# A change to a kernel

A Trainium2 kernel in raw Bass. Each change is traced through the code before it is run; then its result is given, and at the end why.

## The inputs

From the reference program:

~~~python
kernel_name = 'mk_seq_preln_d1_jaxref_r8_6383b8'
~~~

The reference program's inputs, by name, type and shape:

~~~text
L0_attn_x: float32 [8, 512, 128]
L0_attn_Wq: float32 [128, 128]
L0_attn_bq: float32 [128]
L0_attn_Wk: float32 [128, 128]
L0_attn_bk: float32 [128]
L0_attn_Wv: float32 [128, 128]
L0_attn_bv: float32 [128]
L0_attn_q_scale: float32 [8]
L0_attn_q_bias: float32 [8]
L0_attn_k_scale: float32 [8]
L0_attn_k_bias: float32 [8]
L0_attn_v_scale: float32 [8]
L0_attn_v_bias: float32 [8]
L0_attn_Wo: float32 [128, 128]
L0_attn_bo: float32 [128]
L0_ffn_w_gate: int32 [384, 128]
L0_ffn_w_up: int32 [384, 128]
L0_ffn_w_down: int32 [128, 384]
~~~

## The kernel

This version passes the check below. Parts that the changes do not touch are left out, as marked.

~~~python
import numpy as np
import concourse.bass as bass
from concourse import mybir
from contextlib import ExitStack
F32 = mybir.dt.float32
F16 = mybir.dt.float16
I32 = mybir.dt.int32
ALU = mybir.AluOpType
ACT = mybir.ActivationFunctionType
AX = mybir.AxisListType
B, S, D = 8, 512, 128
NH, HD = 16, 8
HID = 384
P = 128
NT = S // P
NF = HID // P
NG = 4
NU = NG * NT
STRIP = 32
HC = HD + 1
NO = 2
SLOTS = 4
SHIFT_SLOT = SLOTS - 1
SHIFT_UNITS = (2.0 ** 15, 2.0 ** 5, 1.0)
SHIFTS = len(SHIFT_UNITS)
LN_EPS, HEAD_EPS = 1e-5, 1e-6
W_SCALE = float(np.float32(1.0 / 127.0))
SCORE_BOUND = 60.0
RSQRT_SEED = float(0x5F3759DF)
UNIT = float(1 << 23)
BIAS = 127
TOP = 13
BOTH_EXPO = 2.0 * (2 * TOP + BIAS)
PLACES = [[(0, 0, 1, 2), (1, 0, 2, 2)], [(0, 2, 1, 1), (1, 1, 1, 1)]]
WARM_UP = 18
WARM_AGAIN = 12
STACK_DMAS = 2
PART_DMAS = sum(len(p) for p in PLACES)
SIDE = {0: ["a_v"], 1: ["a_rq"], 2: ["b_OT1", "a_rk"], 3: ["e_xT", "b_onT"], 4: ["b_Wo"], 5: ["e_q"], 6: ["e_k"],
        7: ["b_x2T"], 8: ["b_g0"], 9: ["b_u0"], 10: ["b_g1", "c_OT0"], 11: ["b_u1"],
        12: ["b_g2"], 13: ["b_u2"], 14: ["b_d0"], 15: ["b_d1"]}
BANK = {"a_v": 1, "a_rq": 2, "b_OT1": 0, "a_rk": 1, "e_xT": 0, "b_onT": 2, "b_Wo": 1, "e_q": 2, "e_k": 0, "b_x2T": 1,
        "b_g0": 2, "b_u0": 0, "b_g1": 1, "c_OT0": 2, "b_u1": 0, "b_g2": 1, "b_u2": 2, "b_d0": 0}
FIRST_SIDE = {1: ["f_xT"], 2: ["f_q"], 3: ["f_k"], 4: ["a_v"], 6: ["e_xT"], 8: ["a_rq"], 9: ["a_rk", "e_q"], 10: ["e_k"],
              11: ["c_OT0"]}
BANK.update({"f_xT": 0, "f_q": 2, "f_k": 0})
SECOND_HALVES = {"b_d1": "b_d0"}
PHASES = {"first": "face", "loop": "abce", "near": "abc", "last": "bc"}
TURNS_AHEAD = {"e": 2, "f": 1, "a": 1, "c": 0, "b": -1}
PROLOGUE = [("e_xT", -2), ("e_q", -2), ("e_k", -2), ("a_v", -1), ("a_rq", -1), ("a_rk", -1)]
def slots_of(phase):
    return FIRST_SIDE if phase == "first" else SIDE
def pieces_of(phase):
    return [p for u in range(NU) for p in slots_of(phase).get(u, [])
            if p[0] in PHASES[phase] and p not in SECOND_HALVES]
def sequence_of(piece, i):
    return i + TURNS_AHEAD[piece[0]]
def occupants_before(phase, i, piece):
    def same_bank(p):
        return BANK[p] == BANK[piece]
    own = [p for p in pieces_of(phase) if same_bank(p)]
    k = own.index(piece)
    if k:
        return [(own[k - 1], sequence_of(own[k - 1], i))]
    if phase == "first":
        p, turn = [(p, turn) for p, turn in PROLOGUE if same_bank(p)][-1]
        return [(p, sequence_of(p, turn))]
    lasts = {[p for p in pieces_of(ph) if same_bank(p)][-1]
             for ph in {"loop": ["first", "loop"], "near": ["loop"], "last": ["near"]}[phase]}
    return [(p, sequence_of(p, i - 1)) for p in sorted(lasts)]
def occupant_in_prologue(k):
    piece = PROLOGUE[k][0]
    same = [(p, turn) for p, turn in PROLOGUE[:k] if BANK[p] == BANK[piece]]
    return [(p, sequence_of(p, turn)) for p, turn in same[-1:]]
def at_least(eng, sem, value):
    if not (isinstance(value, int) and value <= 0):
        eng.wait_ge(sem, value)
def wait_apart(eng, sem, value, passed):
    at_least(eng, sem, value)
    eng.sem_inc(passed, 1)
def build(nc, x_d, Wq_d, bq_d, Wk_d, bk_d, Wv_d, bv_d, qs_d, qb_d, ks_d, kb_d, vs_d, vb_d, Wo_d, bo_d,
          wg_d, wu_d, wd_d, parts_d, out_d):
    ctx = ExitStack()
    with ctx:
        def sb(name, shape, dt=F32):
            return ctx.enter_context(nc.sbuf_tensor(name, shape, dt))
        def ps(name, shape, dt=F32):
            return ctx.enter_context(nc.psum_tensor(name, shape, dt))
        def sem(name):
            return ctx.enter_context(nc.semaphore(name))
        ident = sb("ident", [P, P])
# ... lines 92 to 107 left out
        wgT = sb("wgT", [P, NF, P])
        wuT = sb("wuT", [P, NF, P])
# ... lines 110 to 159 left out
        osb = sb("osb", [P, S])
        rinv = sb("rinv", [P, 2, NT, NG])
        on = sb("on", [P, NT, D])
# ... lines 163 to 173 left out
        x2n = sb("x2n", [P, NT, D])
        x2T = sb("x2T", [P, S])
# ... lines 176 to 179 left out
        scores = ps("scores", [P, 4, S])
        oacc = ps("oacc", [P, S])
        side = ps("side", [P, 3, S])
# ... lines 183 to 200 left out
        out_stored = sem("out_stored")
# ... lines 202 to 256 left out
        on_done = sem("on_done")
        mx_filled = sem("mx_filled")
        mx_taken = sem("mx_taken")
        mxT_filled = sem("mxT_filled")
        mx_part_done = sem("mx_part_done")
        mx_rest_done = sem("mx_rest_done")
        onT_filled = sem("onT_filled")
        onT_done = sem("onT_done")
        xbo_done = sem("xbo_done")
        Wo_filled = sem("Wo_filled")
        x2_done = sem("x2_done")
        stats2_done = sem("stats2_done")
        mv2_done = sem("mv2_done")
        ve2_done = sem("ve2_done")
        rs2_done = sem("rs2_done")
        x2n_done = sem("x2n_done")
        x2T_filled = sem("x2T_filled")
        x2T_done = sem("x2T_done")
        g_filled = sem("g_filled")
        u_filled = sem("u_filled")
        tanh_done = sem("tanh_done")
        ga_done = sem("ga_done")
        h_done = sem("h_done")
        d_filled = sem("d_filled")
        y_done = sem("y_done")
        read_out = {"xT": (xnT_done, 1, 0), "q": (qkc_done, 2, 0), "k": (qkc_done, 2, 1), "v": (vc_done, 1, 0),
                    "rq": (qkf_done, 2, 0), "rk": (qkf_done, 2, 1),
                    "onT": (onT_done, 1, 0), "Wo": (x2_done, 1, 0), "x2T": (x2T_done, 1, 0), "d0": (y_done, 1, 0)}
        read_out.update({f"OT{o}": (on_done, NO, o) for o in range(NO)})
        read_out.update({f"g{j}": (ga_done, NF, j) for j in range(NF)})
        read_out.update({f"u{j}": (h_done, NF, j) for j in range(NF)})
        x_t = x_d.rearrange("b (p t) d -> b p t d", t=NT)
        out_t = out_d.rearrange("b (p t) d -> b p t d", t=NT)
        head_vec = [qs_d, qb_d, ks_d, kb_d, vs_d, vb_d]
        N_W, N_QK_AFF, N_AUX = 3, 4, 2 + 2
        OTs = [side[:, 1, :], side[:, 0, :]]
        onTs = [scores[:, 1, :], scores[:, 2, :]]
        Wos = [scores[:, 0, :], scores[:, 3, :]]
        x2Ts = [side[:, 2, :], oacc[:, :]]
        last_gates = [scores[:, j, :] for j in range(NF)]
        last_ups = [scores[:, 3, :], side[:, 0, :], side[:, 1, :]]
        last_downs = [oacc[:, 0:D], side[:, 2, 0:D], scores[:, 0, 0:D], scores[:, 1, 0:D]]
        HALF_TILES = NT // 2
        half_cols = [slice(0, S // 2), slice(S // 2, S)]
        half_tiles = [range(0, HALF_TILES), range(HALF_TILES, NT)]
        GROUP_DMAS = 2 * SLOTS
        def own_part(eng, which, part, stack):
            if which == 0:
                eng.wait_ge((own_q_high, own_q_low)[part], 1)
            else:
                eng.wait_ge(part_done, part + 1)
            for w, slot, step, n in PLACES[part]:
                if w == which:
                    for r in range(slot, slot + step * n, step):
                        eng.dma_start(stack[r:P:SLOTS, 0, :], parts[0:STRIP, part, which, :]).then_inc(group_loaded, 16)
                    src = parts[:, part:part + 1, which, :]
                    eng.dma_start(parts_d[which, :, slot:slot + step * (n - 1) + 1:step, :],
                                  src if n == 1 else src.broadcast_to((P, n, S))).then_inc(parts_stored, 16)
        def load_second_group(eng, which, stack):
            eng.wait_ge(parts_stored, 16 * PART_DMAS)
            eng.wait_ge(shift_stored, 32)
            src = parts_d[which].rearrange("(c q) r s -> (q r) c s", c=NG)
            eng.dma_start(stack[:, 1, :], src[:, 1, :]).then_inc(stackA_loaded, 16)
        block = ctx.enter_context(nc.Block())
        @block.sync
        def _(sp):
            def load_x(b):
                if not (isinstance(b, int) and b == 0):
                    wait_apart(sp, xn_done, NT * (1 if isinstance(b, int) and b == 2 else b), passed)
                sp.dma_start(x_in[:, :, :], x_t[b, :, :, :]).then_inc(x_loaded, 16)
            def store_parts(b):
                if not (isinstance(b, int) and b == 0):
                    wait_apart(sp, stackB_loaded, 16 * STACK_DMAS * b, passed)
                for part, places in enumerate(PLACES):
                    wait_apart(sp, part_done, 2 * b + part + 1, passed)
                    for which, slot, step, n in places:
                        src = parts[:, part:part + 1, which, :]
                        sp.dma_start(parts_d[which, :, slot:slot + step * (n - 1) + 1:step, :],
                                     src if n == 1 else src.broadcast_to((P, n, S))).then_inc(parts_stored, 16)
            def load_stack(b, half, loaded):
                if isinstance(b, int) and b == 0:
                    assert half == 1
                wait_apart(sp, parts_stored, 16 * PART_DMAS * (b + 1), passed)
                if not (isinstance(b, int) and b == 0):
                    wait_apart(sp, qk_done, 2 * NU * b - (NU if half == 0 else 0), passed)
                for which, stack in ((0, qst), (1, kst)):
                    src = parts_d[which].rearrange("(c q) r s -> (q r) c s", c=NG)
                    sp.dma_start(stack[:, 2 * half:2 * half + 2, :], src[:, 2 * half:2 * half + 2, :])\
                      .then_inc(loaded, 16)
            def load_res(b):
                wait_apart(sp, xbo_done, b, passed)
                sp.dma_start(x_res[:, :, :], x_t[b, :, :, :]).then_inc(xres_loaded, 16)
            def store_out(b):
                wait_apart(sp, y_done, b + 1, passed)
                sp.dma_start(out_t[b, :, :, :], y[:, :, :]).then_inc(out_stored, 16)
            def shift_rows(i):
                sp.wait_ge(mx_part_done, SHIFTS * (i + 1))
                shifts = parts_d[0].rearrange("(h d) r s -> d r h s", d=HD)[0:SHIFTS, SHIFT_SLOT]
                for h in range(NH):
                    sp.dma_start(shifts[:, h, :].rearrange("r (t p) -> t r p", t=NT), mx_parts[NT * h:NT * (h + 1), :, :])\
                      .then_inc(maxes_stored, 16)
                sp.wait_ge(maxes_stored, 16 * NH * (i + 1))
                sp.dma_start(qst[:, :, :], parts_d[0].rearrange("(c q) r s -> (q r) c s", c=NG)).then_inc(shift_loaded, 16)
                sp.wait_ge(shift_loaded, 16 * (i + 1))
                sp.dma_start(parts_d[0, :, SHIFT_SLOT, :], shift_fill[:, 0, :]).then_inc(shift_cleared, 16)
                wait_apart(sp, shift_cleared, 16 * (i + 1), passed)
# ... lines 363 to 366 left out
            def load_affine(k, loaded):
                sp.dma_start(affine[:, k:k + 1],
                             head_vec[k].rearrange("(a d b) -> a d b", a=1, b=1).broadcast_to((NH, HD, 1)))\
                  .then_inc(loaded, 16)
# ... lines 371 to 393 left out
            def turn(i, phase):
                load_stack(i, 1, stackB_loaded)
                with sp.If(needs_max > 0):
                    shift_rows(i)
                if phase in ("first", "loop"):
                    load_x(i + 3)
                if phase != "last":
                    store_parts(i + 1)
                    load_stack(i + 1, 0, stackA_loaded)
                if phase != "first":
                    load_res(i)
                    store_out(i - 1)
            turn(0, "first")
            turn(1, "loop")
            with sp.Fori(2, B - 3) as i:
                turn(i, "loop")
            turn(B - 3, "near")
            turn(B - 2, "near")
            turn(B - 1, "last")
            store_out(B - 1)
            sp.wait_ge(out_stored, 16 * B)
            sp.wait_ge(parts_stored, 16 * PART_DMAS * B)
            with sp.If(needs_max > 0):
                sp.wait_ge(shift_cleared, 16 * B)
        @block.gpsimd
        def _(pool):
            pool.memset(ident[:, :], 0.0).then_inc(filled, 1)
            pool.memset(neg_half[:, :], -0.5).then_inc(filled, 1)
            pool.wait_ge(filled, 2)
            pool.affine_select(out=ident[:, :], in_=ident[:, :], compare_op=ALU.not_equal, fill=1.0, base=0,
                               pattern=[[-1, P]], channel_multiplier=1).then_inc(filled, 1)
            def norm_power(b, mv, ve, rs, mv_done, ve_done, rs_done, half=None):
                tiles, n = (range(NT), 0) if half is None else (half_tiles[half], half)
                ts = slice(tiles[0], tiles[-1] + 1)
                wait_apart(pool, mv_done, NT * b + tiles[-1] + 1, passed)
                pool.tensor_scalar(ve[:, ts], mv[:, ts, 1], LN_EPS, None, ALU.add).then_inc(ve_done, 1)
                pool.wait_ge(ve_done, b + 1 + n)
                pool.tensor_tensor(out=rs[:, ts], in0=ve[:, ts], in1=neg_half[:, ts], op=ALU.pow).then_inc(rs_done, 1)
            def v_squares(b):
                pool.wait_ge(vc_done, b + 1)
                pool.tensor_tensor(out=v_sq[:, :, :], in0=v_c[:, :, :], in1=v_c[:, :, :], op=ALU.mult)\
                    .then_inc(vsq_done, 1)
            def residual(b):
                pool.wait_ge(xres_loaded, 16 * (b + 1))
                at_least(pool, x2_done, b)
                pool.tensor_tensor(out=x_bo[:, :, :], in0=x_res[:, :, :],
                                   in1=bo2_row[:, :].unsqueeze(1).broadcast_to((P, NT, D)), op=ALU.add)\
                    .then_inc(xbo_done, 1)
# ... lines 442 to 450 left out
                def link(ins):
                    steps[0] += 1
                    ins.then_inc(size_step, 1)
                    pool.wait_ge(size_step, steps[0])
# ... lines 455 to 508 left out
                def link(ins):
                    steps[0] += 1
                    ins.then_inc(own_v_step, 1)
                    pool.wait_ge(own_v_step, steps[0])
# ... lines 513 to 528 left out
            def turn(i, phase):
                if "e" in PHASES[phase]:
                    norm_power(i + 2, mv1, ve1, rs1, mv1_done, ve1_done, rs1_done)
                if "a" in PHASES[phase]:
                    v_squares(i + 1)
                if "b" in PHASES[phase]:
                    residual(i - 1)
                    norm_power(i - 1, mv2, ve2, rs2, mv2_done, ve2_done, rs2_done)
# ... lines 537 to 547 left out
        def _(act):
            for k, src in enumerate((Wq_d, Wk_d, Wv_d)):
                act.dma_start(wraw[:, k, :], src).then_inc(w_loaded, 16)
            for k, src in enumerate((bq_d, bk_d, bv_d)):
                act.dma_start(wraw[:, 3 + k, :], src.rearrange("(a n) -> a n", a=1).broadcast_to((P, D)))\
                   .then_inc(b_loaded, 16)
            def floats():
                act.wait_ge(wi_loaded, 48)
                for dst, src, factor in ((wg_f, wg_i, W_SCALE), (wu_f, wu_i, W_SCALE), (wd_f, wd_i, W_SCALE / 2)):
                    act.activation(dst[:, :, :], src[:, :, :], ACT.Copy, scale=factor).then_inc(ints_floated, 1)
            def tanh(b, j, gate):
                act.wait_ge(g_filled, NF * b + j + 1)
                act.activation(th[:, j, :], gate, ACT.Tanh, scale=0.5).then_inc(tanh_done, 1)
            def copy_o(b, o):
                act.wait_ge(pv_done, NU * b + NU // NO * (o + 1))
                at_least(act, OT_filled, NO * b + o)
                act.activation(osb[:, :], oacc[:, :], ACT.Copy).then_inc(osb_done, 1)
            def square(b, w):
                act.wait_ge(qkc_done, 2 * b + w + 1)
                act.activation(qk_sq[:, w, :, :], qk_c[:, w, :, :], ACT.Square).then_inc(qksq_done, 1)
            square(0, 0)
            square(0, 1)
            act.wait_ge(vc_done, 1)
            act.activation(v_sq[:, :, :], v_c[:, :, :], ACT.Square).then_inc(vsq_done, 1)
            floats()
            for m, wT in enumerate((wgT, wuT, wdT)):
                act.wait_ge(wT_filled, m + 1)
                act.activation(wT[:, :, :], scores[:, m, 0:NF * P].rearrange("p (j d) -> p j d", j=NF), ACT.Copy)\
                   .then_inc(wT_copied, 1)
            act.wait_ge(qk_aff_done, 1)
            act.wait_ge(r_filled, 1)
            act.activation(qk_f[:, 0, :], side[:, BANK["a_rq"], :], ACT.Identity, scale=q_aff[:, 0:1], bias=q_aff[:, 1:2])\
               .then_inc(own_q_affine, 1)
            act.activation(parts[:, 0, 0, :], side[:, BANK["a_rq"], :], ACT.Identity, scale=q_aff[:, 0:1],
                           bias=q_aff[:, 1:2]).then_inc(own_q_high, 1)
            own_part(act, 1, 0, kst)
            own_part(act, 1, 1, kst)
            load_second_group(act, 1, kst)
            SQUARES_AT = {6: 0, 7: 1}
            FIRST_SQUARES_AT = {3: (1, 0), 4: (1, 1), 10: (2, 0), 11: (2, 1)}
            TANH_AT = {8: 0, 10: 1, 12: 2}
            def turn(i, phase):
                for u in range(NU):
                    kt = u % NT
                    at_least(act, pv_done, NU * i + u - NT + 1)
                    for c in range(2):
                        act.wait_ge(qk_done, 2 * NU * i + 2 * u + c + 1)
                        act.activation(probs[:, kt, 2 * c:2 * c + 2, :], scores[:, 2 * c:2 * c + 2, :], ACT.Exp)\
                           .then_inc(exp_done, 1)
                    if u == 0 and "b" in PHASES[phase]:
                        copy_o(i - 1, 1)
                    if u == NU // NO:
                        copy_o(i, 0)
                    if phase == "first" and u in FIRST_SQUARES_AT:
                        square(*FIRST_SQUARES_AT[u])
                    if phase == "loop" and u in SQUARES_AT:
                        square(i + 2, SQUARES_AT[u])
                    if "b" in PHASES[phase] and u in TANH_AT:
                        j = TANH_AT[u]
                        tanh(i - 1, j, side[:, BANK[f"b_g{j}"], :])
            turn(0, "first")
            turn(1, "loop")
            with act.Fori(2, B - 2) as i:
                turn(i, "loop")
            turn(B - 2, "near")
            turn(B - 1, "last")
            act.wait_ge(pv_done, NU * B)
            act.wait_ge(OT_filled, NO * (B - 1) + 1)
            for cols in half_cols:
                act.activation(osb[:, cols], oacc[:, cols], ACT.Copy).then_inc(osb_done, 1)
            for j in range(NF):
                tanh(B - 1, j, last_gates[j])
        @block.tensor
        def _(pe):
            pe.wait_ge(filled, 3)
            for _ in range(WARM_UP):
                pe.matmul(scores[:, 3, 0:P], ident[:, :], ident[:, :], start=True, stop=True)
            def prepare_later_weights():
                for m, w in enumerate((wg_f, wu_f, wd_f)):
                    pe.wait_ge(ints_floated, m + 1)
                    for j in range(NF):
                        last = pe.transpose(scores[:, m, j * P:(j + 1) * P], w[:, j, :], ident[:, :])
                    last.then_inc(wT_filled, 1)
            def output_bias_product():
                pe.wait_ge(small_done, 2)
                pe.matmul(oacc[:, 0:D], vb_rep[:, :], wo_raw[:, :], start=True, stop=True).then_inc(bo2_filled, 1)
            def bank_free(occupants, piece):
                for p, b in occupants:
                    if p == "a_rq" and isinstance(b, int) and b == 0:
                        pe.wait_ge(own_q_high, 1)
                    done, per_sequence, place = read_out[p[2:]]
                    at_least(pe, done, per_sequence * b + place + 1)
                return side[:, BANK[piece], :]
            def transposes(dst, src, tiles=range(NT)):
                for k, t in enumerate(tiles):
                    last = pe.transpose(dst[:, k * P:(k + 1) * P], src(t), ident[:, :])
                return last
            def strips(out, weights, moving, start=True, stop=True):
                for c in range(NG):
                    cols = slice(STRIP * c, STRIP * (c + 1))
                    last = pe.matmul(out[cols, :], weights[:, cols], moving, start=start, stop=stop)
                return last
            def piece(name, i, occupants):
                what = name[2:]
                b = sequence_of(name, i)
                bank = bank_free(occupants, SECOND_HALVES.get(name, name))
                if what == "xT":
                    pe.wait_ge(xn_done, NT * (b + 1))
                    transposes(bank, lambda t: xn[:, t, :]).then_inc(xT_filled, 1)
                elif what in ("q", "k", "v"):
                    pe.wait_ge(xnT_done, b + 1)
                    for t in range(NT):
                        last = strips(bank[:, t * D:(t + 1) * D], xnT[:, t * P:(t + 1) * P],
                                      wqkv[:, "qkv".index(what), :])
                    last.then_inc({"q": q_filled, "k": k_filled, "v": v_filled}[what], 1)
                elif what in ("rq", "rk"):
                    w = 0 if what == "rq" else 1
                    pe.wait_ge(qkn_done, 2 * b + w + 1)
                    transposes(bank, lambda t: qk_n[:, w, t, :]).then_inc(r_filled, 1)
                elif what[:2] == "OT":
                    pe.wait_ge(osb_done, NO * b + int(what[2]) + 1)
                    transposes(bank, lambda t: osb[:, t * P:(t + 1) * P]).then_inc(OT_filled, 1)
                elif what == "onT":
                    pe.wait_ge(on_done, NO * (b + 1))
                    transposes(bank, lambda t: on[:, t, :]).then_inc(onT_filled, 1)
                elif what == "Wo":
                    pe.wait_ge(onT_done, b + 1)
                    for t in range(NT):
                        last = strips(bank[:, t * D:(t + 1) * D], onT[:, t * P:(t + 1) * P], wo[:, :])
                    last.then_inc(Wo_filled, 1)
                elif what == "x2T":
                    pe.wait_ge(x2n_done, NT * (b + 1))
                    transposes(bank, lambda t: x2n[:, t, :]).then_inc(x2T_filled, 1)
                elif what[0] in "gu":
                    j = int(what[1])
                    pe.wait_ge(x2T_done, b + 1)
                    strips(bank, (wgT if what[0] == "g" else wuT)[:, j, :], x2T[:, :])\
                      .then_inc(g_filled if what[0] == "g" else u_filled, 1)
                else:
                    pe.wait_ge(h_done, NF * (b + 1))
                    half = int(what[1])
                    for t in (2 * half, 2 * half + 1):
                        for j in range(NF):
                            last = strips(bank[:, t * D:(t + 1) * D], hT[:, j, t * P:(t + 1) * P], wdT[:, j, :],
                                          start=(j == 0), stop=(j == NF - 1))
                    if half == 1:
                        last.then_inc(d_filled, 1)
            def scores_of(i, u, c):
                g, kt = u // NT, u % NT
                at_least(pe, exp_done, 2 * NU * i + 2 * u + c - 1)
                for j in (2 * c, 2 * c + 1):
                    r = slice(STRIP * j, STRIP * (j + 1))
                    last = pe.matmul(scores[:, j, :], kst[r, g, kt * P:(kt + 1) * P], qst[r, g, :],
                                     start=True, stop=True)
                last.then_inc(qk_done, 1)
            def times_v(i, n):
                g, kt = (n % NU) // NT, n % NT
                at_least(pe, exp_done, 2 * NU * i + 2 * n + 2)
                if n % NU in (0, NU // 2):
                    pe.wait_ge(vaugA_done if n % NU == 0 else vaugB_done, i + 1)
                first, last_of_half = n % (NU // NO) == 0, n % (NU // NO) == NU // NO - 1
                if first:
                    at_least(pe, osb_done, NO * i + g // 2)
                for j in range(NG):
                    last = pe.matmul(oacc[STRIP * j:STRIP * (j + 1), :], vaug[:, kt, NG * g + j, :],
                                     probs[:, kt, j, :], start=first, stop=last_of_half)
                last.then_inc(pv_done, 1)
            def row_max_scores(i):
                for h in range(NH):
                    g, j = h // NG, h % NG
                    r = slice(STRIP * j, STRIP * (j + 1))
                    for t in range(NT):
                        n = NT * h + t
                        at_least(pe, mx_taken, NH * NT * i + n - 3 if n >= 4 else NH * NT * i)
                        pe.matmul(scores[:, n % 4, :], qst[r, g, t * P:(t + 1) * P], kst[r, g, :],
                                  start=True, stop=True).then_inc(mx_filled, 1)
                wait_apart(pe, mx_taken, NH * NT * (i + 1), passed)
                pe.transpose(scores[0:NH * NT, 0, 0:P], mx[:, :, :], ident[:, :]).then_inc(mxT_filled, 1)
                pe.wait_ge(shift_loaded, 16 * (i + 1))
            for k, (name, turn_before) in enumerate(PROLOGUE):
                if k == 1:
                    pe.wait_ge(w_centred, 1)
                if name == "a_rq":
                    prepare_later_weights()
                piece(name, turn_before, occupant_in_prologue(k))
            pe.wait_ge(wT_copied, 3)
            for _ in range(WARM_AGAIN):
                pe.matmul(scores[:, 3, 0:P], ident[:, :], ident[:, :], start=True, stop=True)
            output_bias_product()
            pe.wait_ge(flag_ready, 1)
            needs_max = pe.value_load(flag[0:1, 0:1], min_val=0, max_val=1)
            def turn(i, phase):
                if phase == "first":
                    pe.wait_ge(group_loaded, 16 * GROUP_DMAS)
                else:
                    pe.wait_ge(stackA_loaded, 16 * STACK_DMAS * (i + 1))
                with pe.If(needs_max > 0):
                    if phase == "first":
                        pe.wait_ge(stackA_loaded, 16 * STACK_DMAS)
                    pe.wait_ge(stackB_loaded, 16 * STACK_DMAS * (i + 1))
                    at_least(pe, exp_done, 2 * NU * i)
                    row_max_scores(i)
                for u in range(NU):
                    if phase == "first" and u == NT:
                        pe.wait_ge(stackA_loaded, 16 * STACK_DMAS)
                    if u == NU // 2:
                        pe.wait_ge(stackB_loaded, 16 * STACK_DMAS * (i + 1))
                    todo = [p for p in slots_of(phase).get(u, []) if p[0] in PHASES[phase]]
                    scores_of(i, u, 0)
                    scores_of(i, u, 1)
                    if phase == "first" and u == 1:
                        pe.wait_ge(bo2_done, 1)
                    if u >= 1 or phase != "first":
                        times_v(i, u - 1)
                    for name in todo:
                        piece(name, i, [] if name in SECOND_HALVES else occupants_before(phase, i, name))
            turn(0, "first")
            turn(1, "loop")
            with pe.Fori(2, B - 2) as i:
                turn(i, "loop")
            turn(B - 2, "near")
            turn(B - 1, "last")
            times_v(B, -1)
            pe.wait_ge(y_done, B - 1)
            for half, tiles in enumerate(half_tiles):
                pe.wait_ge(osb_done, NO * (B - 1) + 2 + half)
                transposes(OTs[half], lambda t: osb[:, t * P:(t + 1) * P], tiles).then_inc(OT_filled, 1)
            for half, tiles in enumerate(half_tiles):
                pe.wait_ge(on_done, NO * (B - 1) + 2 + half)
                transposes(onTs[half], lambda t: on[:, t, :], tiles).then_inc(onT_filled, 1)
            for half, tiles in enumerate(half_tiles):
                pe.wait_ge(onT_done, B + half)
                for k, t in enumerate(tiles):
                    last = pe.matmul(Wos[half][:, k * D:(k + 1) * D], onT[:, t * P:(t + 1) * P], wo[:, :],
                                     start=True, stop=True)
                last.then_inc(Wo_filled, 1)
            def last_x2T(half):
                tiles = half_tiles[half]
                pe.wait_ge(x2n_done, NT * (B - 1) + tiles[-1] + 1)
                transposes(x2Ts[half], lambda t: x2n[:, t, :], tiles).then_inc(x2T_filled, 1)
            def last_products(half, banks, w, done):
                cols = half_cols[half]
                for j in range(NF):
                    last = pe.matmul(banks[j][:, cols], w[:, j, :], x2T[:, cols], start=True, stop=True)
                    if half == 1:
                        last.then_inc(done, 1)
            last_x2T(0)
            pe.wait_ge(x2T_done, B)
            last_products(0, last_gates, wgT, g_filled)
            last_x2T(1)
            last_products(0, last_ups, wuT, u_filled)
            pe.wait_ge(x2T_done, B + 1)
            last_products(1, last_gates, wgT, g_filled)
            last_products(1, last_ups, wuT, u_filled)
            for j in range(NF):
                pe.wait_ge(h_done, NF * (B - 1) + j + 1)
                for t in range(NT):
                    down = pe.matmul(last_downs[t], hT[:, j, t * P:(t + 1) * P], wdT[:, j, :],
                                     start=(j == 0), stop=(j == NF - 1))
                    if j == NF - 1:
                        down.then_inc(d_filled, 1)
        @block.vector
        def _(dve):
            def centre(rows, loaded, n, k):
                dve.wait_ge(loaded, 16 * n)
                heads = wraw[:, rows, :].rearrange("p k (h d) -> p (k h) d", d=HD)
                sums = head_sum[:, 3 * NH * k:3 * NH * (k + 1)]
                dve.reduce_sum(sums, heads, AX.X).then_inc(head_sums_done, 1)
                dve.wait_ge(head_sums_done, k + 1)
                dve.scalar_tensor_tensor(out=wqkv[:, rows, :].rearrange("p k (h d) -> p (k h) d", d=HD),
                                         in0=sums.unsqueeze(2).broadcast_to((P, 3 * NH, HD)),
                                         scalar=-1.0 / HD, in1=heads, op0=ALU.mult, op1=ALU.add).then_inc(w_centred, 1)
            def centre_weights():
                centre(slice(0, 3), w_loaded, N_W, 0)
            def centre_biases():
                centre(slice(3, 6), b_loaded, 3, 1)
            def prepare_small():
                dve.wait_ge(aux_loaded, 16 * N_AUX)
                dve.tensor_copy(vb_rep[:, :], affine[:, 5:6].broadcast_to((P, P))).then_inc(small_done, 1)
                dve.tensor_scalar(wo[:, :], wo_raw[:, :], affine[:, 4:5], None, ALU.mult).then_inc(small_done, 1)
            def output_bias():
                dve.wait_ge(bo2_filled, 1)
                dve.tensor_tensor(out=bo2_row[:, :], in0=oacc[:, 0:D], in1=bo_row[:, :], op=ALU.add)\
                   .then_inc(bo2_done, 1)
            def score_bound():
                steps = [0]
                def link(ins):
                    steps[0] += 1
                    ins.then_inc(bound_step, 1)
                    dve.wait_ge(bound_step, steps[0])
# ... lines 838 to 845 left out
                dve.tensor_scalar(flag[:, :], bnd[:, 7:8], 1.0, None, ALU.add).then_inc(flag_ready, 1)
            def norm_stats(b, src, stats, mv, src_ready, stats_done, mv_done, tiles=range(NT)):
                src_ready()
                for t in tiles:
                    dve.bn_stats(stats[:, t, :], src[:, t, :]).then_inc(stats_done, 1)
                for t in tiles:
                    wait_apart(dve, stats_done, NT * b + t + 1, passed)
                    dve.bn_aggr(mv[:, t, :], stats[:, t, :]).then_inc(mv_done, 1)
            def norm_apply(b, src, dst, mv, rs, rs_done, done, half=None):
                tiles, n = (range(NT), 0) if half is None else (half_tiles[half], half)
                dve.wait_ge(rs_done, b + 1 + n)
                for t in tiles:
                    dve.tensor_scalar(dst[:, t, :], src[:, t, :], mv[:, t, 0:1], rs[:, t:t + 1],
                                      ALU.subtract, ALU.mult).then_inc(done, 1)
            def x_source(b):
                return x_in1 if isinstance(b, int) and b == 1 else x_in
            def x_arrived(b):
                if isinstance(b, int) and b < 2:
                    dve.wait_ge((x_loaded, x1_loaded)[b], 16)
                else:
                    dve.wait_ge(x_loaded, 16 * b)
            def ln1_stats(b):
                norm_stats(b, x_source(b), stats1, mv1, lambda: x_arrived(b), stats1_done, mv1_done)
            def ln1_apply(b):
                norm_apply(b, x_source(b), xn, mv1, rs1, rs1_done, xn_done)
            def copy_xT(b):
                dve.wait_ge(xT_filled, b + 1)
                dve.tensor_copy(xnT[:, :], side[:, BANK["e_xT"], :])\
                   .then_inc(xnT_done, 1)
            def centred(b, w):
                name, sem_f = (("e_q", q_filled), ("e_k", k_filled))[w]
                dve.wait_ge(sem_f, b + 1)
                dve.tensor_tensor(out=qk_c[:, w, :, :],
                                  in0=side[:, BANK[name], :].rearrange("p (t d) -> p t d", t=NT),
                                  in1=wqkv[:, 3 + w, :].unsqueeze(1).broadcast_to((P, NT, D)), op=ALU.add)\
                   .then_inc(qkc_done, 1)
            def centred_v(b):
                dve.wait_ge(v_filled, b + 1)
                at_least(dve, vaugB_done, b)
                dve.tensor_tensor(out=v_c[:, :, :],
                                  in0=side[:, BANK["a_v"], :].rearrange("p (t d) -> p t d", t=NT),
                                  in1=wqkv[:, 5, :].unsqueeze(1).broadcast_to((P, NT, D)), op=ALU.add)\
                   .then_inc(vc_done, 1)
            def sums_v(b):
                dve.wait_ge(vsq_done, b + 1)
                dve.reduce_sum(v_sum[:, :], v_sq[:, :, :].rearrange("p t (h d) -> p (t h) d", d=HD), AX.X)\
                   .then_inc(vsum_done, 1)
                dve.wait_ge(vsum_done, b + 1)
                dve.tensor_scalar(hv[:, 2, :, :].rearrange("p t h -> p (t h)"), v_sum[:, :], 1.0 / HD, HEAD_EPS,
                                  ALU.mult, ALU.add).then_inc(hv_v_done, 1)
            def sums_qk(b):
                dve.wait_ge(qksq_done, 2 * (b + 1))
                dve.reduce_sum(qk_sum[:, :], qk_sq[:, :, :, :].rearrange("p w t (h d) -> p (w t h) d", d=HD), AX.X)\
                   .then_inc(qksum_done, 1)
                dve.wait_ge(qksum_done, b + 1)
                dve.tensor_scalar(hv[:, 0:2, :, :].rearrange("p w t h -> p (w t h)"), qk_sum[:, :], 1.0 / HD, HEAD_EPS,
                                  ALU.mult, ALU.add).then_inc(hv_done, 1)
            n_qk = 2 * NT * NH
            v_all, y_all, t_all = (z[:, :, :, :].rearrange("p w t h -> p (w t h)") for z in (hv, hy, ht))
            RUN_OF_QK = slice(0, n_qk)
            def newton_step(run, k, cols):
                def step(ins, n):
                    ins.then_inc(newton, 1)
                    dve.wait_ge(newton, 8 * run + 3 * k + n)
                v, y, t = v_all[:, cols], y_all[:, cols], t_all[:, cols]
                step(dve.tensor_tensor(out=t, in0=y, in1=y, op=ALU.mult), 1)
                step(dve.scalar_tensor_tensor(out=t, in0=t, scalar=-0.5, in1=v, op0=ALU.mult, op1=ALU.mult), 2)
                last = dve.scalar_tensor_tensor(out=y, in0=t, scalar=1.5, in1=y, op0=ALU.add, op1=ALU.mult)
                if k < 2:
                    step(last, 3)
                else:
                    last.then_inc(rsqrt_done, 1)
            def rsqrt_begin(run, cols=slice(0, n_qk + NT * NH)):
                dve.tensor_scalar(y_all[:, cols].bitcast(I32), v_all[:, cols].bitcast(I32), -0.5, RSQRT_SEED,
                                  ALU.mult, ALU.add).then_inc(seed_done, 1)
                dve.wait_ge(seed_done, run + 1)
                newton_step(run, 0, cols)
            def rsqrt_end(run, cols=slice(0, n_qk + NT * NH)):
                newton_step(run, 1, cols)
                newton_step(run, 2, cols)
            def heads_normed(b):
                dve.wait_ge(rsqrt_done, b + 1)
                for w in range(2):
                    dve.tensor_tensor(out=qk_n[:, w, :, :].rearrange("p t (h d) -> p (t h) d", d=HD),
                                      in0=qk_c[:, w, :, :].rearrange("p t (h d) -> p (t h) d", d=HD),
                                      in1=hy[:, w, :, :].rearrange("p t h -> p (t h)").unsqueeze(2)
                                      .broadcast_to((P, NT * NH, HD)), op=ALU.mult).then_inc(qkn_done, 1)
            def affined(b, w):
                name = ("a_rq", "a_rk")[w]
                dve.wait_ge(r_filled, 2 * b + w + 1)
                sc, bi = ((q_aff[:, 0:1], q_aff[:, 1:2]), (k_aff[:, 0:1], k_aff[:, 1:2]))[w]
                dve.tensor_scalar(qk_f[:, w, :], side[:, BANK[name], :], sc, bi, ALU.mult, ALU.add).then_inc(qkf_done, 1)
            def own_parts():
                dve.wait_ge(r_filled, 2)
# ... lines 940 to 951 left out
            def first_part(b):
                at_least(dve, parts_stored, 16 * PART_DMAS * b)
                if isinstance(b, int) and b == 1:
                    dve.wait_ge(group_loaded, 16 * GROUP_DMAS)
                dve.wait_ge(qkf_done, 2 * (b + 1))
                dve.tensor_copy(parts[:, 0, :, :], qk_f[:, :, :]).then_inc(part_done, 1)
            def second_part(b):
                dve.wait_ge(part_done, 2 * b + 1)
                dve.tensor_tensor(out=parts[:, 1, :, :], in0=qk_f[:, :, :], in1=parts[:, 0, :, :], op=ALU.subtract)\
                   .then_inc(part_done, 1)
# ... lines 962 to 992 left out
            def copy_onT(b):
                dve.wait_ge(onT_filled, b + 1)
                dve.tensor_copy(onT[:, :], side[:, BANK["b_onT"], :])\
                   .then_inc(onT_done, 1)
            def ln2_stats(b):
                dve.wait_ge(Wo_filled, b + 1)
                dve.wait_ge(xbo_done, b + 1)
                dve.tensor_tensor(out=x2[:, :, :], in0=side[:, BANK["b_Wo"], :].rearrange("p (t d) -> p t d", t=NT),
                                  in1=x_bo[:, :, :], op=ALU.add).then_inc(x2_done, 1)
                norm_stats(b, x2, stats2, mv2, lambda: dve.wait_ge(x2_done, b + 1), stats2_done, mv2_done)
            def ln2_apply(b):
                norm_apply(b, x2, x2n, mv2, rs2, rs2_done, x2n_done)
            def copy_x2T(b):
                dve.wait_ge(x2T_filled, b + 1)
                dve.tensor_copy(x2T[:, :], side[:, BANK["b_x2T"], :])\
                   .then_inc(x2T_done, 1)
            def silu(b, j, gate):
                dve.wait_ge(tanh_done, NF * b + j + 1)
                dve.scalar_tensor_tensor(out=ga[:, j, :], in0=th[:, j, :], scalar=1.0, in1=gate,
                                         op0=ALU.add, op1=ALU.mult)\
                   .then_inc(ga_done, 1)
            def times_up(b, j, up):
                dve.wait_ge(u_filled, NF * b + j + 1)
                dve.wait_ge(ga_done, NF * b + j + 1)
                dve.tensor_tensor(out=hT[:, j, :], in0=up, in1=ga[:, j, :], op=ALU.mult)\
                   .then_inc(h_done, 1)
            def silu_up(b, j):
                silu(b, j, side[:, BANK[f"b_g{j}"], :])
                times_up(b, j, side[:, BANK[f"b_u{j}"], :])
            def result(b):
                dve.wait_ge(d_filled, b + 1)
                at_least(dve, out_stored, 16 * b)
                dve.tensor_tensor(out=y[:, :, :], in0=side[:, BANK["b_d0"], :].rearrange("p (t d) -> p t d", t=NT),
                                  in1=x2[:, :, :], op=ALU.add).then_inc(y_done, 1)
            def row_maxima(i):
                for n in range(NH * NT):
                    dve.wait_ge(mx_filled, NH * NT * i + n + 1)
                    dve.tensor_reduce(out=mx[:, n // NT, n % NT:n % NT + 1], in_=scores[:, n % 4, :], axis=AX.X,
                                      op=ALU.max, negate=True).then_inc(mx_taken, 1)
                dve.wait_ge(mxT_filled, i + 1)
                at_least(dve, maxes_stored, 16 * NH * i)
# ... lines 1034 to 1072 left out
            def turn(i, phase):
# ... lines 1074 to 1158 left out
                if behind:
                    result(i - 1)
            turn(0, "first")
            turn(1, "loop")
            with dve.Fori(2, B - 2) as i:
# ... lines 1164 to 1168 left out
            for half in range(2):
                ts = slice(half * HALF_TILES, (half + 1) * HALF_TILES)
                o = OTs[half][:, 0:S // 2].rearrange("p (t j x) -> p t j x", t=HALF_TILES, j=NG)
                dve.wait_ge(OT_filled, lastO + 2 + half)
                for k in range(2):
# ... lines 1174 to 1176 left out
                for k in range(2):
                    h0 = NG * (2 + k)
                    last = dve.tensor_tensor(
                        out=on[:, ts, h0 * HD:(h0 + NG) * HD].rearrange("p t (j d) -> p t j d", d=HD),
                        in0=o[:, :, :, HC * k:HC * k + HD],
                        in1=rinv[:, k, ts, :].unsqueeze(3).broadcast_to((P, HALF_TILES, NG, HD)), op=ALU.mult)
                last.then_inc(on_done, 1)
            for half, cols in enumerate(half_cols):
                dve.wait_ge(onT_filled, B + half)
                dve.tensor_copy(onT[:, cols], onTs[half][:, 0:S // 2]).then_inc(onT_done, 1)
            dve.wait_ge(xbo_done, B)
            for half in range(2):
                ts = slice(half * HALF_TILES, (half + 1) * HALF_TILES)
                dve.wait_ge(Wo_filled, B + half)
                dve.tensor_tensor(out=x2[:, ts, :],
                                  in0=Wos[half][:, 0:S // 2].rearrange("p (t d) -> p t d", t=HALF_TILES),
                                  in1=x_bo[:, ts, :], op=ALU.add).then_inc(x2_done, 1)
                norm_stats(B - 1, x2, stats2, mv2, lambda: dve.wait_ge(x2_done, B + half), stats2_done, mv2_done,
                           half_tiles[half])
            for half in range(2):
                norm_apply(B - 1, x2, x2n, mv2, rs2, rs2_done, x2n_done, half)
            for half, cols in enumerate(half_cols):
                dve.wait_ge(x2T_filled, B + half)
                dve.tensor_copy(x2T[:, cols], x2Ts[half][:, 0:S // 2]).then_inc(x2T_done, 1)
            silu(B - 1, 0, last_gates[0])
            for j in range(NF):
                if j + 1 < NF:
                    silu(B - 1, j + 1, last_gates[j + 1])
                times_up(B - 1, j, last_ups[j])
            dve.wait_ge(out_stored, 16 * (B - 1))
            for t in range(NT):
                dve.wait_ge(d_filled, B + t)
                last = dve.tensor_tensor(out=y[:, t, :], in0=last_downs[t], in1=x2[:, t, :], op=ALU.add)
            last.then_inc(y_done, 1)
INPUTS = ["L0_attn_x", "L0_attn_Wq", "L0_attn_bq", "L0_attn_Wk", "L0_attn_bk", "L0_attn_Wv", "L0_attn_bv",
          "L0_attn_q_scale", "L0_attn_q_bias", "L0_attn_k_scale", "L0_attn_k_bias", "L0_attn_v_scale",
          "L0_attn_v_bias", "L0_attn_Wo", "L0_attn_bo", "L0_ffn_w_gate", "L0_ffn_w_up", "L0_ffn_w_down"]
def kernel(**inputs):
    from concourse import bacc
    from concourse.bass_utils import run_bass_kernel_spmd
    nc = bacc.Bacc("TRN2", target_bir_lowering=False, num_devices=1)
    arrays, args = {}, []
    for name in INPUTS:
        a = np.ascontiguousarray(inputs[name])
        arrays["in_" + name] = a
        args.append(nc.dram_tensor("in_" + name, a.shape, mybir.dt.from_np(a.dtype), kind="ExternalInput").ap())
    parts = nc.dram_tensor("parts_dram", (2, P, SLOTS, S), F16, kind="Internal").ap()
    out = nc.dram_tensor("out_dram", (B, S, D), F32, kind="ExternalOutput").ap()
    build(nc, *args, parts, out)
    r = run_bass_kernel_spmd(nc, [arrays], core_ids=[0])
    return r.results[0]["out_dram"]
~~~

## The check

Each version is built for the chip and then run in the instruction-level simulator with its race detector on. The run must end, and the outputs must be finite and agree with the reference within bounds. A version can fail by a data race, a semaphore race, a deadlock, NaN or inf, wrong values, a read of memory that it has not written, or a refusal by the build. The simulator fills memory that was never written with NaN and refuses most reads of bytes that still belong to an earlier tile.

## Change 1, to the kernel above

~~~diff
--- before.py
+++ after.py
@@ -34,6 +34,9 @@
 PLACES = [[(0, 0, 1, 2), (1, 0, 2, 2)], [(0, 2, 1, 1), (1, 1, 1, 1)]]
 WARM_UP = 18
 WARM_AGAIN = 12
+WARM_FIRST = 6
+WARM_UNIT = 4
+WARM_LAST = {"osb": 2, "on": 2, "x2n": 11, "x2T": 3}
 STACK_DMAS = 2
 PART_DMAS = sum(len(p) for p in PLACES)
 SIDE = {0: ["a_v"], 1: ["a_rq"], 2: ["b_OT1", "a_rk"], 3: ["e_xT", "b_onT"], 4: ["b_Wo"], 5: ["e_q"], 6: ["e_k"],
@@ -272,6 +275,7 @@
         x2n_done = sem("x2n_done")
         x2T_filled = sem("x2T_filled")
         x2T_done = sem("x2T_done")
+        last_x2T_done = sem("last_x2T_done")
         g_filled = sem("g_filled")
         u_filled = sem("u_filled")
         tanh_done = sem("tanh_done")
@@ -295,7 +299,7 @@
         x2Ts = [side[:, 2, :], oacc[:, :]]
         last_gates = [scores[:, j, :] for j in range(NF)]
         last_ups = [scores[:, 3, :], side[:, 0, :], side[:, 1, :]]
-        last_downs = [oacc[:, 0:D], side[:, 2, 0:D], scores[:, 0, 0:D], scores[:, 1, 0:D]]
+        last_downs = [oacc[:, 0:D], side[:, 2, 0:D], scores[:, 0, 0:D], scores[:, 3, 0:D]]
         HALF_TILES = NT // 2
         half_cols = [slice(0, S // 2), slice(S // 2, S)]
         half_tiles = [range(0, HALF_TILES), range(HALF_TILES, NT)]
@@ -410,8 +414,9 @@
             turn(B - 3, "near")
             turn(B - 2, "near")
             turn(B - 1, "last")
-            store_out(B - 1)
-            sp.wait_ge(out_stored, 16 * B)
+            sp.wait_ge(y_done, B)
+            sp.dma_start(out_t[B - 1, :, 0:HALF_TILES, :], y[:, 0:HALF_TILES, :]).then_inc(out_stored, 16)
+            sp.wait_ge(out_stored, 16 * (B + 1))
             sp.wait_ge(parts_stored, 16 * PART_DMAS * B)
             with sp.If(needs_max > 0):
                 sp.wait_ge(shift_cleared, 16 * B)
@@ -615,13 +620,20 @@
             act.wait_ge(OT_filled, NO * (B - 1) + 1)
             for cols in half_cols:
                 act.activation(osb[:, cols], oacc[:, cols], ACT.Copy).then_inc(osb_done, 1)
+            for half, cols in enumerate(half_cols):
+                act.wait_ge(x2T_filled, B + half)
+                act.activation(x2T[:, cols], x2Ts[half][:, 0:S // 2], ACT.Copy).then_inc(last_x2T_done, 1)
             for j in range(NF):
                 tanh(B - 1, j, last_gates[j])
+            act.wait_ge(y_done, B + 1)
+            act.dma_start(out_t[B - 1, :, HALF_TILES:NT, :], y[:, HALF_TILES:NT, :]).then_inc(out_stored, 16)
         @block.tensor
         def _(pe):
             pe.wait_ge(filled, 3)
-            for _ in range(WARM_UP):
-                pe.matmul(scores[:, 3, 0:P], ident[:, :], ident[:, :], start=True, stop=True)
+            def keep_warm(n, out):
+                for _ in range(n):
+                    pe.matmul(out, ident[:, :], ident[:, :], start=True, stop=True)
+            keep_warm(WARM_UP, scores[:, 3, 0:P])
             def prepare_later_weights():
                 for m, w in enumerate((wg_f, wu_f, wd_f)):
                     pe.wait_ge(ints_floated, m + 1)
@@ -731,9 +743,9 @@
                     prepare_later_weights()
                 piece(name, turn_before, occupant_in_prologue(k))
             pe.wait_ge(wT_copied, 3)
-            for _ in range(WARM_AGAIN):
-                pe.matmul(scores[:, 3, 0:P], ident[:, :], ident[:, :], start=True, stop=True)
+            keep_warm(WARM_AGAIN, scores[:, 3, 0:P])
             output_bias_product()
+            keep_warm(WARM_FIRST, scores[:, 3, 0:P])
             pe.wait_ge(flag_ready, 1)
             needs_max = pe.value_load(flag[0:1, 0:1], min_val=0, max_val=1)
             def turn(i, phase):
@@ -755,6 +767,8 @@
                     todo = [p for p in slots_of(phase).get(u, []) if p[0] in PHASES[phase]]
                     scores_of(i, u, 0)
                     scores_of(i, u, 1)
+                    if phase == "first" and u == 0:
+                        keep_warm(WARM_UNIT, side[:, 0, 0:P])
                     if phase == "first" and u == 1:
                         pe.wait_ge(bo2_done, 1)
                     if u >= 1 or phase != "first":
@@ -768,10 +782,12 @@
             turn(B - 2, "near")
             turn(B - 1, "last")
             times_v(B, -1)
+            keep_warm(WARM_LAST["osb"], scores[:, 0, 0:P])
             pe.wait_ge(y_done, B - 1)
             for half, tiles in enumerate(half_tiles):
                 pe.wait_ge(osb_done, NO * (B - 1) + 2 + half)
                 transposes(OTs[half], lambda t: osb[:, t * P:(t + 1) * P], tiles).then_inc(OT_filled, 1)
+            keep_warm(WARM_LAST["on"], scores[:, 0, 0:P])
             for half, tiles in enumerate(half_tiles):
                 pe.wait_ge(on_done, NO * (B - 1) + 2 + half)
                 transposes(onTs[half], lambda t: on[:, t, :], tiles).then_inc(onT_filled, 1)
@@ -781,24 +797,26 @@
                     last = pe.matmul(Wos[half][:, k * D:(k + 1) * D], onT[:, t * P:(t + 1) * P], wo[:, :],
                                      start=True, stop=True)
                 last.then_inc(Wo_filled, 1)
-            def last_x2T(half):
-                tiles = half_tiles[half]
+            keep_warm(WARM_LAST["x2n"], scores[:, 1, 0:P])
+            for half, tiles in enumerate(half_tiles):
                 pe.wait_ge(x2n_done, NT * (B - 1) + tiles[-1] + 1)
                 transposes(x2Ts[half], lambda t: x2n[:, t, :], tiles).then_inc(x2T_filled, 1)
-            def last_products(half, banks, w, done):
+                if half == 0:
+                    keep_warm(WARM_LAST["x2T"], scores[:, 1, 0:P])
+            def last_product(bank, weights, half):
                 cols = half_cols[half]
-                for j in range(NF):
-                    last = pe.matmul(banks[j][:, cols], w[:, j, :], x2T[:, cols], start=True, stop=True)
-                    if half == 1:
-                        last.then_inc(done, 1)
-            last_x2T(0)
-            pe.wait_ge(x2T_done, B)
-            last_products(0, last_gates, wgT, g_filled)
-            last_x2T(1)
-            last_products(0, last_ups, wuT, u_filled)
-            pe.wait_ge(x2T_done, B + 1)
-            last_products(1, last_gates, wgT, g_filled)
-            last_products(1, last_ups, wuT, u_filled)
+                return pe.matmul(bank[:, cols], weights, x2T[:, cols], start=True, stop=True)
+            for j in range(NF):
+                for half in range(2):
+                    if j == 0:
+                        pe.wait_ge(last_x2T_done, half + 1)
+                    if j == 0 and half == 0:
+                        pe.wait_ge(x2_done, B + 1)
+                    last = last_product(last_gates[j], wgT[:, j, :], half)
+                last.then_inc(g_filled, 1)
+                for half in range(2):
+                    last = last_product(last_ups[j], wuT[:, j, :], half)
+                last.then_inc(u_filled, 1)
             for j in range(NF):
                 pe.wait_ge(h_done, NF * (B - 1) + j + 1)
                 for t in range(NT):
@@ -1195,19 +1213,15 @@
                            half_tiles[half])
             for half in range(2):
                 norm_apply(B - 1, x2, x2n, mv2, rs2, rs2_done, x2n_done, half)
-            for half, cols in enumerate(half_cols):
-                dve.wait_ge(x2T_filled, B + half)
-                dve.tensor_copy(x2T[:, cols], x2Ts[half][:, 0:S // 2]).then_inc(x2T_done, 1)
-            silu(B - 1, 0, last_gates[0])
             for j in range(NF):
-                if j + 1 < NF:
-                    silu(B - 1, j + 1, last_gates[j + 1])
+                silu(B - 1, j, last_gates[j])
                 times_up(B - 1, j, last_ups[j])
             dve.wait_ge(out_stored, 16 * (B - 1))
             for t in range(NT):
                 dve.wait_ge(d_filled, B + t)
                 last = dve.tensor_tensor(out=y[:, t, :], in0=last_downs[t], in1=x2[:, t, :], op=ALU.add)
-            last.then_inc(y_done, 1)
+                if t % HALF_TILES == HALF_TILES - 1:
+                    last.then_inc(y_done, 1)
 INPUTS = ["L0_attn_x", "L0_attn_Wq", "L0_attn_bq", "L0_attn_Wk", "L0_attn_bk", "L0_attn_Wv", "L0_attn_bv",
           "L0_attn_q_scale", "L0_attn_q_bias", "L0_attn_k_scale", "L0_attn_k_bias", "L0_attn_v_scale",
           "L0_attn_v_bias", "L0_attn_Wo", "L0_attn_bo", "L0_ffn_w_gate", "L0_ffn_w_up", "L0_ffn_w_down"]
~~~

### Trace

1. Hunks in order.
- Constants WARM_FIRST 6, WARM_UNIT 4, WARM_LAST.
- New semaphore `last_x2T_done`.
- `last_downs[3]` moves from scores bank 1 to scores bank 3.
- SP tail: stores y tiles 0:2 at `y_done` B and waits for `out_stored` 16*(B+1).
- ACT tail: two x2T copies from side 2 and oacc, then the tanhs, then a store of y tiles 2:4.
- PE: `keep_warm` helper; six matmuls into scores 3 after the bias product; four into side 0 at unit 0 of the first turn; warmers in scores 0 and 1 in the tail; gate and up products reordered per j.
- DVE tail: x2T copies removed, silu/times_up interleaved per j, `y_done` raised at t=1 and t=3.

2. WARM_FIRST writes `scores[:, 3, 0:P]` from ident. Does anything still read scores 3? The weight transposes used scores 0, 1, 2 and `pe.wait_ge(wT_copied, 3)` covers their readers; WARM_AGAIN already wrote scores 3 from the same engine. Outside the `needs_max` branch the next reader is an Exp behind `qk_done`, which follows on PE; inside it, DVE's row maximum behind `mx_filled`, which follows on PE too. The bias result lies in oacc, another bank, so DVE's read of it does not meet these writes. Closed.

3. WARM_UNIT writes `side[:, 0, 0:P]` at u=0. Who last used side 0? In the prologue, e_xT (bank 0), then e_k (bank 0). e_k is read by `centred(0, 1)` on DVE, raising `qkc_done` to 2. PE has no direct wait on that value here. But prologue a_rq waits `qkn_done` ≥ 1. That comes from `heads_normed(0)`, behind `sums_qk`, which waits `qksq_done` 2; ACT's `square(0, 1)` raises it after `qkc_done` ≥ 2. So PE has passed the e_k read transitively. The other prologue pieces lie in banks 1 and 2. The next occupant, f_xT at u=1, is on PE after the warmers, and its own wait still stands. The left-out DVE bodies (own_parts, fill_v) name only the piece a_rk, not in bank 0 as far as the printed BANK table shows. No conflict follows.

4. Tail warmers. "osb" writes scores 0 after `times_v(B, -1)`, whose wait is 2*16*8 - 2 + 2 = 256 = every Exp done. "on" writes scores 0 before Wos[0] uses it, on the same engine; DVE meanwhile reads OTs, side 1 and 0. "x2n" writes scores 1, which was onTs[0]; DVE's copy out of it is behind `pe.wait_ge(onT_done, B + half)`, passed for 8 and 9. DVE may then be reading Wos in scores 0 and 3, different banks. "x2T" writes scores 1 while ACT may read side 2. Every warmer has start=True and nothing accumulates across it.

5. x2T by ACT. `x2T_filled` is 7 before the tail, then 8 and 9; ACT waits 8 and 9. Is the old x2T content (sequence 6) still being read? PE's g/u products of sequence 6 come earlier in PE order than the transposes that raise 8, and the Trainium skill states matmuls complete in program order. DVE's old write was seen by PE through `x2T_done`. So the write is ordered against both. Nothing in the tail waits on `x2T_done` now; its former waits were replaced by `last_x2T_done` 1 and 2. ACT reads side 2 while PE writes oacc: different banks. oacc's earlier readers, the osb copies, are behind `osb_done` 16 and 17 before PE's transposes. ACT may read PSUM and write fp32 SBUF; legal.

6. Gate and up products. Does PE overwrite Wos early? Wos[0]=scores 0 and Wos[1]=scores 3 are read by DVE's x2 adds, formerly ordered through the DVE x2T copies. Now `pe.wait_ge(x2_done, B + 1)` stands before the first gate: 7 from the turns plus 2 halves = 9. Closed. Gates 1 and 2 use scores 1 and 2, freed by `onT_done` 8 and 9. Ups 1 and 2 use side 0 and 1, freed by `on_done`.
For j=0: half 0 reads x2T columns 0:256 after count 1, while ACT writes 256:512; half 1 waits count 2. The second start=True clears bits over the bank but leaves data; neither half accumulates later, so both stay. `g_filled` and `u_filled` rise once per j, to 22, 23, 24, after the half-1 matmul. ACT waits 21+j+1 and DVE `times_up` the same.

7. Cycle question: DVE silu 0, up 0, silu 1... needs tanh 0 (gate 0), up 0, then tanh 1. PE issues gate 0, up 0, gate 1, up 1, gate 2, up 2 without waiting on h. ACT's tanhs follow its copies, which need only x2n, coming from DVE and Pool work before the silus. No cycle.

8. Downs. At j=0 PE waits `h_done` 22, raised by times_up 0. Targets: oacc and side 2 (ACT copies done, `last_x2T_done` 2 passed), scores 0 (gate 0: tanh 0 and silu 0 done before times_up 0), scores 3 (up 0: read by that very times_up). With the old scores 1, silu 1 would now still be ahead; the moved bank answers this. DVE/ACT still read scores 1, 2, side 0, 1: disjoint from the four targets. Each target has its own bank, so the j=0 start does not break another sum. hT slice j is written before its wait; hT of sequence 6 was consumed before `d_filled` 7, which DVE met in `result`.

9. Output. `d_filled` goes 8..11 with DVE waits B+t. `y_done`: 7, then 8 at t=1, 9 at t=3. SP's store at 8 reads tiles 0:2 while DVE writes 2:4: disjoint. Is tile 0 complete when t=1's increment fires? The skill calls VectorE strict FIFO, so the increment of the later add covers the former. ACT waits 9. Both source and destination shapes are [128, 2, 128]. Seven earlier stores give 112, two more 144 = 16*9, the final wait. Can DVE's wait for 112 be met by the new stores' increments? Both stores need y_done ≥ 8, raised after that wait; so no. The dropped `passed` increment has no waiter among the printed lines.

10. Remaining: parts of turn, divide and others are left out; their printed interfaces are unchanged. The riskiest new accesses are the gate 0 product over Wos[0] and the down into scores 3; `pe.wait_ge(x2_done, B + 1)` closes the first and the `h_done` wait closes the second. No fault was found; the forecast is that the version passes.

Verdict before the run: it passes the check (chance of passing: 92 in 100).

### Result

The version passed the check. It also gave the right result on a Trainium2 chip.

## Why change 1 passed

A near version failed with a data race:

~~~text
PsumBankConflict: PSUM bank conflict (core 0): PE WRITE(scores) and the earlier Activation READ(scores) both use PSUM bank 1, partitions 0-31, and nothing orders them: the earlier instruction is Activation instruction #335 and engine PE is only synchronized with Activation instructions through #334.
Prior Instruction I-1320 : ACT Activation wait:S[g_filled]>=23 out=[dt.float32@th_set+512:[[1536, 128], [1, 512]]] in=[dt.float32@scores_set+512:[[2048, 128], [1, 512]], 0, 0.5, 0] func=ActivationFunctionType.Tanh  update:S[tanh_done]++1
[cut]
~~~

From that version to this one:

~~~diff
--- before.py
+++ after.py
@@ -300,5 +300,5 @@
         last_gates = [scores[:, j, :] for j in range(NF)]
         last_ups = [scores[:, 3, :], side[:, 0, :], side[:, 1, :]]
-        last_downs = [oacc[:, 0:D], side[:, 2, 0:D], scores[:, 0, 0:D], scores[:, 1, 0:D]]
+        last_downs = [oacc[:, 0:D], side[:, 2, 0:D], scores[:, 0, 0:D], scores[:, 3, 0:D]]
         HALF_TILES = NT // 2
         half_cols = [slice(0, S // 2), slice(S // 2, S)]
~~~

The easiest place to break was the fourth down target. The change makes PE emit gate and up per `j`, and DVE run `silu(B - 1, j, last_gates[j])` then `times_up(B - 1, j, last_ups[j])`, so the first down, behind `h_done` ≥ 22, follows only tanh 0, silu 0 and times_up 0.

With `scores[:, 1, 0:D]` as the fourth target, PE writes bank 1 while tanh 1 may still read gate 1 there. The near version's message names exactly this: a PE write to scores bank 1 against the Tanh that waits `g_filled` ≥ 23 (gate 1), with PE synchronized only through the preceding Activation instruction, #334, likely tanh 0. The only differing line is `last_downs`.

In the passing version `scores[:, 3, 0:D]` was up 0, read only by times_up 0, whose increment makes `h_done` 22. `pe.wait_ge(h_done, NF * (B - 1) + j + 1)` therefore orders that read before the write. The kernel before the change could use bank 1 because `silu(B - 1, j + 1, last_gates[j + 1])` ran before `times_up(B - 1, j, last_ups[j])`, so 22 also implied tanh 1 and silu 1.

The rule, from the message and the PSUM skill page: two engines' accesses to one bank and quadrant must be ordered, whatever the address.

The trace in hindsight. The forecast was right. Step 8 decided it: it places up 0 in scores 3, freed by the same times_up that raises `h_done` to 22, and says that with scores 1 silu 1 "would now still be ahead". The near version's message confirms that hazard, on tanh 1.

Recounted: `g_filled` 22 to 24, `x2_done` 9, `d_filled` 8 to 11, `out_stored` 112 and 144 all hold.

Step 3 rested partly on left-out DVE bodies, and step 10 on other left-out lines. The pass settles both doubts for the simulator, and the chip run gave the right result.

To carry over. When a tail is reordered so that one product's counter is raised earlier, recheck every PSUM bank that later matmuls reuse: the wait must still imply that the bank's last reader on each engine, here a tanh on ScalarE, has finished.
